# A change to a kernel

A Trainium2 kernel in raw Bass. Each change is traced through the code before it is run; then its result is given, and at the end why.

## The inputs

From the reference program:

~~~python
kernel_name = 'mk_seq_postln_d2_jaxref_r8_47fc44'
~~~

The reference program's inputs, by name, type and shape:

~~~text
L0_attn_hidden_states: float32 [4, 256, 256]
L0_attn_Wq: float32 [3072, 256]
L0_attn_Wk: float32 [3072, 256]
L0_attn_Wv: float32 [2048, 256]
L0_attn_Wo: float32 [256, 2048]
L0_ffn_W1: float32 [1024, 256]
L0_ffn_W2: float32 [256, 1024]
L0_ffn_W3: float32 [1024, 256]
L1_attn_norm1_w: float32 [256]
L1_attn_wq: float32 [256, 128]
L1_attn_wk: float32 [256, 128]
L1_attn_wv: float32 [256, 256]
L1_attn_w_ig: float32 [256, 8]
L1_attn_b_ig: float32 [8]
L1_attn_w_fg: float32 [256, 8]
L1_attn_b_fg: float32 [8]
L1_attn_w_og: float32 [256, 256]
L1_attn_mh_w: float32 [256]
L1_attn_w_out: float32 [256, 256]
L1_attn_norm2_w: float32 [256]
L1_attn_w_gate: float32 [256, 1024]
L1_attn_w_up: float32 [256, 1024]
L1_attn_w_down: float32 [1024, 256]
L1_ffn_w_gate: int8 [256, 1024]
L1_ffn_w_up: int8 [256, 1024]
L1_ffn_w_down: int8 [1024, 256]
L1_ffn_s_gate: float32 [1024]
L1_ffn_s_up: float32 [1024]
L1_ffn_s_down: float32 [256]
~~~

## The kernel

This version passes the check below. Parts that the changes do not touch are left out, as marked.

~~~python
import math
import numpy as np
import concourse.bass as bass
from concourse import mybir
from contextlib import ExitStack
F32 = mybir.dt.float32
F32R = mybir.dt.float32r
I8 = mybir.dt.int8
ACT = mybir.ActivationFunctionType
ALU = mybir.AluOpType
AX = mybir.AxisListType
P = 128
B, S, D = 4, 256, 256
# ... lines 14 to 22 left out
RING = 5
# ... lines 24 to 27 left out
def attention(nc, keep, x_tok, x_T, w_att, w_ffn0, w2_raw, rope, ident_d, had_d):
# ... lines 29 to 31 left out
    both = keep["both"] = ExitStack()
# ... lines 33 to 36 left out
    with ExitStack() as ctx:
# ... lines 38 to 54 left out
        raw = sb("raw", [P, RING, PIECE], F32)
# ... lines 56 to 85 left out
        raw_in = [sem(f"raw_in{i}") for i in range(RING)]
# ... lines 87 to 159 left out
        def _(sp):
# ... lines 161 to 188 left out
            def load_second(i):
                sp.wait_ge(w_split, i + 1)
                sp.wait_ge(raw_in[i], 16)
                sp.dma_start(raw[:, i, :], w_att[0, :, RING + i, :]).then_inc(raw_in[i], 16)
# ... lines 193 to 211 left out
            def emit(s, k, g):
                last_group = k == 13 or k == 14
                pieces = FT if last_group else GP
                def load(i):
                    src = w_ffn0[:, i, :] if last_group else w_att[g + 1, :, i, :]
                    sp.dma_start(raw[:, i % RING, :], src).then_inc(raw_in[i % RING], 16)
                if k % 4 == 1:
                    for i in range(RING):
                        sp.wait_ge(w_split, GP * (g + 1) - RING + i + 1)
                        sp.wait_ge(raw_in[i], 32)
                        load(i)
                if k % 4 == 2:
                    for i in range(RING, pieces):
                        sp.wait_ge(w_split, GP * (g + 1) + i - RING + 1)
                        sp.wait_ge(raw_in[i % RING], 48)
# ... lines 227 to 241 left out
        def _(pe):
# ... lines 243 to 249 left out
            def project(out, p, toks):
                for c in range(2):
                    w = slice((2 * (p % 2) + c) * P, (2 * (p % 2) + c + 1) * P)
                    at = 2 * (p // 2)
                    last = three(out[:, c * S:(c + 1) * S], [(WBh[:, at + t, w], WBl[:, at + t, w]) for t in range(KT)],
                                 [(xTh[:, t, toks], xTl[:, t, toks]) for t in range(KT)])
                return last
            def rope_piece(s, k, p):
# ... lines 258 to 266 left out
                project(rope_bank(k, p), p, slice(b * S, b * S + S)).then_inc(rope_ready, 1)
# ... lines 268 to 285 left out
            def piece(s, k, p):
# ... lines 287 to 291 left out
                if p < 6:
                    last = project(out, p, slice(b * S, b * S + S))
# ... lines 294 to 461 left out
        def plan(text):
            return [(word[0], int(word[1:])) for word in text.split()]
# ... lines 464 to 466 left out
        def _(act):
# ... lines 468 to 494 left out
            def weight_piece(i, g, free):
                act.wait_ge(*free)
                act.wait_ge(raw_in[i % RING], 32 * g + 16 * (i // RING + 1))
                act.activation(weights(i, True), raw[:, i % RING, :], ACT.Copy).then_inc(w_hi, 1)
# ... lines 499 to 542 left out
            for what, i in START_ACT:
# ... lines 544 to 546 left out
                elif what == "w":
                    act.wait_ge(raw_in[i % RING], 16 * (i // RING + 1))
                    act.activation(weights(i, True), raw[:, i % RING, :], ACT.Copy).then_inc(w_hi, 1)
# ... lines 550 to 567 left out
        def _(dve):
# ... lines 569 to 664 left out
            for what, i in START_DVE:
# ... lines 666 to 669 left out
                elif what == "w":
                    dve.wait_ge(w_hi, i + 1)
                    dve.tensor_tensor(weights(i, False), raw[:, i % RING, :], weights(i, True).bitcast(F32),
# ... lines 673 to 692 left out
        def _(pool):
# ... lines 694 to 707 left out
            def split_piece(n, i):
                pool.wait_ge(w_hi, n + 1)
                pool.tensor_tensor(weights(i, False), raw[:, i % RING, :], weights(i, True).bitcast(F32),
# ... lines 711 to 796 left out
def layers(nc, keep, wl_d, wg_d, bg_d, cols_d, mask_d, wm_d, w8_d, sdown_d, out_d):
    xTh, xTl, WBh, WBl, xres, ident, stage, QKh, QKl = (
        keep[k] for k in ("xTh", "xTl", "WBh", "WBl", "xres", "ident", "stage", "QKh", "QKl"))
    with keep["both"], ExitStack() as ctx:
# ... lines 801 to 814 left out
        raw = sb("raw2", [P, RING, PIECE])
# ... lines 816 to 852 left out
        OUTS = pb("OUTS", (P, 2, 512))
        TB, X = keep["TB"], keep["X"]
        names = """wl_in wg_in small_in consts_set wg_hi wg_split wl_hi wl_split int8_in int8_done wm_hi wm_split
            ln_stats ln_aggr ln_var rstd_ready x_new ssq_ready ms_ready rms_ready xs_ready xs_copied
            xt_ready xt_hi xt_split x_added scaled stored
            bgs_ready qk_ready qk_hi qk_split vog_ready v_taken og_ready gates_ready gates_tanh sp_ready
            chain_step m_ready nm_ready m_out masked_rows rows_ready gcol_ready enm_ready
            st_ready e_ready c_ready pv_ready vt_ready back_ready taken abs_ready nn_ready n2_ready n2_squared sq_ready msq_ready hv_ready
            hsc_ready hs_ready ho_ready hoT_ready hoT_hi hoT_split wo_ready x1_ready x1_mid""".split()
        s_ = {n: sem("l_" + n) for n in names}
# ... lines 863 to 865 left out
        wm_in = [sem(f"l_wm_in{i}") for i in range(RING)]
# ... lines 867 to 909 left out
        def act_ssq(act, k, c):
            x_done, read = settle(act, (N_LN[1] if k == 1 else 0) + c + 1, N_T[k] + c)
            act.wait_ge(s_["x_new" if k == 1 else "x1_ready"], x_done)
            act.wait_ge(s_["xt_ready"], read)
            for t in range(TT):
                last = act.activation(xs[:, t, :], rms_src(k)[:, c, t, :], ACT.Square, accum_out=ssq[:, t:t + 1])
            last.then_inc(s_["ssq_ready"], 1)
# ... lines 917 to 929 left out
        def pe_T(pe, k, c):
            n = N_T[k] + c
            if k in N_RMS:
                pe.wait_ge(s_["xs_ready"], N_RMS[k] + c + 1)
            elif k == 3:
                pe.wait_ge(s_["xs_copied"], c + 1)
            else:
                pe.wait_ge(s_["x_new"], N_LN[k] + c + 1)
            if not (isinstance(n, int) and n == 0):
                pe.wait_ge(s_["xt_split"], n)
            for f in range(KT):
                for t in range(TT):
                    src = xs[:, t, f * P:(f + 1) * P] if k else res_v[:, c, t, f * P:(f + 1) * P]
                    last = pe.transpose(TB[:, f * S + t * P:f * S + (t + 1) * P], src, ident[:, :])
            last.then_inc(s_["xt_ready"], 1)
# ... lines 945 to 997 left out
        def ffn_pe(pe, kind, first_hook=None, second_hook=None):
# ... lines 999 to 1052 left out
            def hook(k, c, ht):
                if k == 0 and ht == 4:
                    pe_T(pe, 0, B - 2)
                if ht == t_step(kind, k):
                    pe_T(pe, k, c)
# ... lines 1058 to 1064 left out
        def ffn_act(act, kind, first_hook=None, second_hook=None):
# ... lines 1066 to 1081 left out
            def hook(k, c, ht):
                if k == 0 and ht == 5:
                    act_hi(act, 0, B - 2)
                if ht == 3 and k in N_RMS:
                    act_ssq(act, k, c)
# ... lines 1087 to 1110 left out
                u, y = UG[ht % 4][:, S:2 * S], gb[:, ht % 2, 0:S]
                if kind == 2:
                    dve.scalar_tensor_tensor(y, u, cols[:, C_SU + ht:C_SU + ht + 1], ga[:, ht % 2, 0:S],
                                             ALU.mult, ALU.mult).then_inc(q["gated"], 1)
                else:
                    dve.tensor_tensor(y, u, ga[:, ht % 2, 0:S], ALU.mult).then_inc(q["gated"], 1)
            def lo(c, ht):
                dve.wait_ge(q["f_hi"], FT * c + ht + 1)
                dve.tensor_tensor(fl[:, ht, :], gb[:, ht % 2, 0:S], fh[:, ht, :].bitcast(F32),
                                  ALU.subtract).then_inc(q["f_lo"], 1)
            def step(c, ht, first):
                gate(c, ht, first)
                if ht:
                    lo(c, ht - 1)
                elif not first:
                    lo(c - 1, FT - 1)
            chunks(dve, kind, step, lambda k, c, ht: dve_hook(dve, kind, k, c, ht), first_hook, second_hook)
            lo(B - 1, FT - 1)
        PAIRS = HM // 2
        def stack(c, i):
            return WI[:, 3 * c + i, :]
        heads_v = OUTS[:, :, :].rearrange("p t (h n) -> p t h n", h=HM)[:, :, :, 0:DH + 1]
        gate_sums = [bank[0:2 * 32, i * S:(i + 1) * S] for bank in (X[:, :], OUTS[:, 1, :]) for i in range(2)]
        hraw_v = hraw[:, :, :].rearrange("p t (h n) -> p t h n", h=HM)
        def mlp_place(i, hi):
            if i < FT:
                return (WBh if hi else WBl)[:, i, :]
            at = slice(2 * (i - FT), 2 * (i - FT) + 2)
            return (WDh if hi else WDl)[:, at, :].rearrange("p a d -> p (a d)")
        KIND_OF = {1: 0, 3: 1, 4: 2}
        def dve_hook(dve, kind, k, c, ht):
            late = kind == 2 and k == BEFORE[2]
            if k == 0 and ht == 1:
                dve_apply(dve, 0, B - 2)
            if k == 0 and ht == 5:
                dve_lo(dve, 0, B - 2)
            if ht == (0 if late else 2) and k in KIND_OF:
                add_out(dve, KIND_OF[k], c)
            if ht == (4 if late or k == 4 else 2) and k != 2:
                dve_stats(dve, k, c)
            if ht == (6 if late or k == 4 else 3) and k != 2:
                dve_apply(dve, k, c)
            if ht == 4 and k in N_RMS:
                dve_xs(dve, k, c)
            if k in N_T and t_step(kind, k) is not None and ht == t_step(kind, k) + 1:
                dve_lo(dve, k, c)
        def ffn_pool(pool, kind, extra=None):
            def one(k, c):
                if k != 2:
                    pool_ln(pool, k, c)
                if k in N_RMS:
                    pool_rms(pool, k, c)
            if kind:
                one(BEFORE[kind], B - 1)
            with pool.Fori(1, B) as c:
                one(AFTER[kind], c - 1)
                if extra:
                    extra(c)
        block = ctx.enter_context(nc.Block())
        @block.sync
        def _(sp):
            sp.dma_start(cols[:, :], cols_d).then_inc(s_["small_in"], 16)
            sp.dma_start(bg[:, :], bg_d).then_inc(s_["small_in"], 16)
            sp.dma_start(mask[:, :], mask_d).then_inc(s_["small_in"], 16)
            sp.dma_start(sdown[:, :], sdown_d.broadcast_to([P, D])).then_inc(s_["small_in"], 16)
            sp.dma_start(stage1[:, 0:2 * KT * WIDE], wg_d).then_inc(s_["wg_in"], 16)
            sp.dma_start(raw[:, :, :], wl_d).then_inc(s_["wl_in"], 16)
            for i in range(RING):
                sp.wait_ge(s_["wl_split"], i + 1)
                sp.dma_start(raw[:, i, :], wm_d[:, i, :]).then_inc(wm_in[i], 16)
            def m_first(quarter):
                at = slice(2 * quarter, 2 * quarter + 2)
                sp.dma_start(A[0][:, at, :], scr_m[0:1, at, :].broadcast_to([P, 2, S + P])).then_inc(quarter_in[quarter], 16)
            def m_rows(c, half):
                at = slice(4 * half, 4 * half + 4)
                if c > 1:
                    sp.wait_ge(s_["e_ready"], HM * (c - 2) + 4 * half + 4)
                sp.dma_start(A[c % 2][:, at, :], scr_m[c:c + 1, at, :].broadcast_to([P, 4, S + P])).then_inc(a_half[c % 2][half], 16)
            def more(lo_, hi_):
                for i in range(lo_, hi_):
# ... lines 1191 to 1197 stand in the diff
            sp.dma_start(out_rows[:, S:S + P], M[:, P:S]).then_inc(s_["m_out"], 16)
# ... lines 1199 to 1205 stand in the diff
            sp.wait_ge(s_["wm_split"], 12)
            sp.dma_start(raw8_words, w8_d).then_inc(s_["int8_in"], 16)
            with sp.Fori(0, B - 1) as c:
                sp.wait_ge(s_["x_new"], N_LN[4] + c + 1)
                sp.dma_start(out_d.rearrange("(c t p) d -> c p t d", p=P, t=TT)[c], res_v[:, c, :, :]).then_inc(s_["stored"], 16)
            for t in range(TT):
                sp.wait_ge(s_["x_new"], N_LN[4] + B + t)
                sp.dma_start(out_d.rearrange("(c t p) d -> c p t d", p=P, t=TT)[B - 1, :, t, :],
                             res_v[:, B - 1, t, :]).then_inc(s_["stored"], 16)
            sp.wait_ge(s_["stored"], 16 * (B + 1))
        @block.tensor
        def _(pe):
            ffn_pe(pe, 0)
            def six(out, lhs, rhs):
                for t in range(KT):
                    pe.matmul(out, lhs[t][0], rhs[t][0], start=(t == 0), stop=False)
                    pe.matmul(out, lhs[t][0], rhs[t][1], start=False, stop=False)
                    last = pe.matmul(out, lhs[t][1], rhs[t][0], start=False, stop=(t == KT - 1))
                return last
            def x_parts(c):
                return [(xh_v[:, t, c, :], xl_v[:, t, c, :]) for t in range(KT)]
            def project_gates(c, n=1):
                pe.wait_ge(s_["xt_split"], N_T[1] + c + n)
                if c == 0:
                    pe.wait_ge(s_["wg_split"], 1)
                    pe.wait_ge(s_["x_added"], N_ADD[3])
                out = X[0:2 * 32, :] if n == 2 else gate_sums[c]
                for t in range(KT):
                    for i, (w, x) in enumerate(((WGh, xh_v), (WGh, xl_v), (WGl, xh_v))):
                        last = pe.matmul(out, w[:, t, :], x[:, t, c:c + n, :], start=(t == 0 and i == 0),
                                         stop=(t == KT - 1 and i == 2))
                last.then_inc(s_["gates_ready"], 1)
            def project_part(c, i, which=range(2)):
                if c == 0:
                    pe.wait_ge(s_["wl_split"], LP - 1)
                else:
                    pe.wait_ge(s_["qk_split"], 2 * c - 1 + i)
                for n in which:
                    w = slice((2 * i + n) * P, (2 * i + n + 1) * P)
                    last = six(UG[i][:, n * S:(n + 1) * S], [(WLh[:, t, w], WLl[:, t, w]) for t in range(KT)],
                               x_parts(c))
                if which[-1] == 1:
                    last.then_inc(s_["qk_ready"], 1)
            def project_vog(c, t):
                if c:
                    pe.wait_ge(s_["og_ready"], 2 * (c - 1) + t + 1)
                rows = slice(t * P, (t + 1) * P)
                six(UG[2 + t][:, :], [(xh_v[:, f, c, rows], xl_v[:, f, c, rows]) for f in range(KT)],
                    [(WLh[:, 2 + f, :], WLl[:, 2 + f, :]) for f in range(KT)]).then_inc(s_["vog_ready"], 1)
            def project(c):
                project_part(c, 0)
                project_part(c, 1)
                project_vog(c, 0)
                project_vog(c, 1)
            def rows_T():
                pe.wait_ge(s_["nm_ready"], 1)
                for i, row in enumerate((gr, nm)):
                    for t in range(TT):
                        at = (2 * i + t) * P
                        last = pe.transpose(X[:, at:at + P], row[:, t * P:(t + 1) * P], ident[:, :])
                last.then_inc(s_["rows_ready"], 1)
            def scores(c, h):
                r, n = slice(32 * (h % 4), 32 * (h % 4) + 32), (h // 4) * S
                if h == 0:
                    pe.wait_ge(s_["qk_split"], 2 * B if c == 0 else 2 * (c + 1))
                if c or h >= 2:
                    pe.wait_ge(s_["c_ready"], HM * c + h - 1)
                bank = UG[h % 2]
                for keys, q, out in ((n, slice(n, n + S), bank[:, 0:S]), (n + P, slice(n + P, n + S), bank[:, S:S + P])):
                    pe.matmul(out, stack(c, 1)[r, keys:keys + P], stack(c, 0)[r, q], start=True, stop=False)
                    last = pe.matmul(out, stack(c, 2)[r, keys:keys + P], stack(c, 0)[r, q], start=False, stop=True)
                last.then_inc(s_["st_ready"], 1)
            def values(c, pair):
                two = (2 * pair, 2 * pair + 1)
                pe.wait_ge(s_["c_ready"], HM * c + 2 * pair + 2)
                if c == 0 and pair == 0:
                    pe.wait_ge(s_["og_ready"], TT * B)
                if c or pair >= 2:
                    pe.wait_ge(s_["vt_ready"], HM // 2 * c + pair - 1)
                w = [weight_buf[(HM * c + h) % 4] for h in two]
                out = [UG[2 + pair % 2][i * 64:i * 64 + DH + 1, 0:S] for i in range(2)]
                for i, h in enumerate(two):
                    pe.matmul(out[i][:, 0:P], V1[:, c, 0, h, :], w[i][:, 0:P], start=True, stop=True)
                for i, h in enumerate(two):
                    pe.matmul(out[i][:, P:S], V1[:, c, 0, h, :], w[i][:, P:S], start=True, stop=False)
                for i, h in enumerate(two):
                    pe.matmul(out[i][:, P:S], V1[:, c, 1, h, :], w[i][:, S:S + P], start=False,
                              stop=True).then_inc(s_["pv_ready"], 1)
            def back(c, pair):
                pe.wait_ge(s_["vt_ready"], HM // 2 * c + pair + 1)
                if c and pair == 0:
                    pe.wait_ge(s_["taken"], c)
                for t in range(TT):
                    last = pe.transpose(OUTS[:, t, pair * P:pair * P + PAIR], gt[0:PAIR, pair % 2, t * P:(t + 1) * P],
                                        ident[0:PAIR, 0:PAIR])
                last.then_inc(s_["back_ready"], 1)
            def heads_T(c):
                pe.wait_ge(s_["ho_ready"], c + 1)
                if c:
                    pe.wait_ge(s_["x1_ready"], c)
                else:
                    pe.wait_ge(s_["enm_ready"], 1)
                for f in range(KT):
                    for t in range(TT):
                        last = pe.transpose(X[:, f * S + t * P:f * S + (t + 1) * P], ho[:, t, f * P:(f + 1) * P],
                                            ident[:, :])
                last.then_inc(s_["hoT_ready"], 1)
            def project_out(c):
                pe.wait_ge(s_["hoT_split"], c + 1)
                if c == 0:
                    pe.wait_ge(s_["wl_split"], LP)
                for t in range(TT):
                    rows = slice(t * P, (t + 1) * P)
                    last = six(X[:, t * D:(t + 1) * D], [(hTh[:, f, rows], hTl[:, f, rows]) for f in range(KT)],
                               [(WLh[:, 4, f * D:(f + 1) * D], WLl[:, 4, f * D:(f + 1) * D]) for f in range(KT)])
                last.then_inc(s_["wo_ready"], 1)
            def keep_busy(n):
                for _ in range(n):
                    pe.matmul(TB[:, :], WLh[:, 1, 0:P], WLh[:, 2, :], start=True, stop=True)
            def heads(c):
                if c == 0:
                    scores(0, 0)
                    scores(0, 1)
                    keep_busy(4)
                for pair in range(PAIRS):
                    if pair + 1 < PAIRS:
                        scores(c, 2 * pair + 2)
                        scores(c, 2 * pair + 3)
                    elif c + 1 < B:
                        scores(c + 1, 0)
                        scores(c + 1, 1)
                    if pair == 2 and c >= 2:
                        project_out(c - 2)
                    if (c, pair) in ((2, 0), (2, 1), (3, 0)):
                        keep_busy(1)
                    values(c, pair)
                    if pair:
                        back(c, pair - 1)
                    elif c:
                        back(c - 1, PAIRS - 1)
                    if pair == 0 and c >= 2:
# ... lines 1347 to 1363 stand in the diff
            rows_T()
            project(3)
            for c in range(B):
                heads(c)
            def finish_heads(k, c, ht):
                if ht == 0:
                    back(3, PAIRS - 1)
                if ht == 1:
                    heads_T(2)
                    pe_T(pe, 2, 1)
                if ht == 2:
                    project_out(2)
                if ht == 5:
                    heads_T(3)
                if ht == 6:
                    pe_T(pe, 2, 2)
                if ht == 7:
                    project_out(3)
            def finish_last(ht):
                if ht == 2:
                    pe_T(pe, 2, 3)
            ffn_pe(pe, 1, finish_heads, finish_last)
            def turn_last(ht):
                if ht == 0:
                    pe_T(pe, 3, 3)
            ffn_pe(pe, 2, None, turn_last)
        @block.scalar
        def _(act):
            ffn_act(act, 0)
            act.wait_ge(s_["wg_in"], 16)
            act.activation(WG_parts[0], wg_f, ACT.Copy).then_inc(s_["wg_hi"], 1)
            act.wait_ge(s_["small_in"], 16 * 4)
            act.activation(nn[:, 0:1], cols[:, C_LO:C_LO + 1], ACT.Exp)
            def evac_q(c):
                act.wait_ge(s_["qk_ready"], 2 * c + 1)
                if c:
                    act.wait_ge(s_["qk_split"], 2 * c - 1)
                act.activation(q_hi, UG[0][:, :], ACT.Copy).then_inc(s_["qk_hi"], 1)
            def evac_k(c):
                act.wait_ge(s_["qk_ready"], 2 * c + 2)
                act.activation(stack(c, 1), UG[1][:, :], ACT.Copy,
                               scale=cols[:, C_SIGN:C_SIGN + 1]).then_inc(s_["qk_hi"], 1)
            def evac_og(c):
                for t in range(TT):
                    act.wait_ge(s_["v_taken"], 2 * c + t + 1)
                    act.activation(og_v[:, c, t, :], UG[2 + t][:, D:2 * D], ACT.Tanh, scale=0.5).then_inc(s_["og_ready"], 1)
            def gates_tanh(c):
                act.wait_ge(s_["gates_ready"], max(c, 1))
                if c == 0:
                    act.wait_ge(s_["bgs_ready"], 1)
                for n in range(2):
                    at = slice(32 * n, 32 * n + 32)
                    last = act.activation(gt[32 * c:32 * c + 32, n, :], gate_sums[c][at, :], ACT.Tanh, scale=1.0 / CAP,
                                          bias=bgs[at, n:n + 1])
                last.then_inc(s_["gates_tanh"], 1)
            def gates_exp():
                act.wait_ge(s_["gates_tanh"], B)
                act.activation(gt[:, 1, :], gt[:, 1, :], ACT.Exp, scale=-CAP).then_inc(s_["gates_tanh"], 1)
            def gates_log():
                act.wait_ge(s_["gates_tanh"], B + 1)
                act.activation(gt[:, 1, :], gt[:, 1, :], ACT.Ln, bias=1.0).then_inc(s_["sp_ready"], 1)
            def exp_nm():
                act.wait_ge(s_["gcol_ready"], 1)
                act.activation(enm[:, :, :], X[:, S:2 * S].rearrange("p (t h) -> p t h", t=TT),
                               ACT.Exp).then_inc(s_["enm_ready"], 1)
            def decay(c, h):
                if h % 2 == 0:
                    act.wait_ge(s_["masked_rows"], HM // 2 * c + h // 2 + 1)
                if c or h >= 4:
                    act.wait_ge(s_["c_ready"], HM * c + h - 3)
                e, a, at = decay_buf[(HM * c + h) % 4], A[c % 2], 32 * c + h
                act.activation(e[:, 0:S], a[:, h, 0:S], ACT.Exp, scale=-1.0, bias=gcol[:, 0, at:at + 1])
                act.activation(e[:, S:S + P], a[:, h, S:S + P], ACT.Exp, scale=-1.0,
                               bias=gcol[:, 1, at:at + 1]).then_inc(s_["e_ready"], 1)
            def take_pair(c, pair):
                act.wait_ge(s_["pv_ready"], HM * c + 2 * pair + 2)
                if c or pair >= 2:
                    act.wait_ge(s_["back_ready"], HM // 2 * c + pair - 1)
                act.activation(gt[0:PAIR, pair % 2, :], UG[2 + pair % 2][0:PAIR, 0:S], ACT.Copy).then_inc(s_["vt_ready"], 1)
            def take(c):
                act.wait_ge(s_["back_ready"], HM // 2 * (c + 1))
                if c:
                    act.wait_ge(s_["ho_ready"], c)
                act.activation(hraw_v, heads_v, ACT.Copy).then_inc(s_["taken"], 1)
            def squares(c):
                act.wait_ge(s_["taken"], c + 1)
                if c:
                    act.wait_ge(s_["hoT_ready"], c)
                for t in range(TT):
                    last = act.activation(ho[:, t, :].rearrange("p (h n) -> p h n", h=HM),
                                          hraw_v[:, t, :, 0:DH], ACT.Square, scale=math.sqrt(4.0 / DH))
                last.then_inc(s_["sq_ready"], 1)
            def hoT(c):
                act.wait_ge(s_["hoT_ready"], c + 1)
                if c:
                    act.wait_ge(s_["wo_ready"], c)
                for f in range(KT):
                    last = act.activation(hTh[:, f, :], X[:, f * S:(f + 1) * S], ACT.Copy,
                                          scale=cols[:, C_MH + f:C_MH + f + 1])
                last.then_inc(s_["hoT_hi"], 1)
            def mlp_hi(lo_, hi_):
                for i in range(lo_, hi_):
                    act.wait_ge(wm_in[i % RING], 16 * (i // RING + 1))
# ... lines 1467 to 1498 stand in the diff
            decay(0, 1)
            evac_og(3)
            decay(0, 2)
            decay(0, 3)
            for c in range(B):
                for pair in range(PAIRS):
                    if pair:
                        take_pair(c, pair - 1)
                    elif c:
                        take_pair(c - 1, PAIRS - 1)
                    if pair == 1 and c:
                        take(c - 1)
                    if pair == 1 and c >= 2:
                        hoT(c - 2)
                    if pair == 1 and c:
                        squares(c - 1)
                    for u in (HM * c + 2 * pair + 4, HM * c + 2 * pair + 5):
                        if u < HM * B:
                            decay(u // HM, u % HM)
                    if pair == 2 and c >= 3:
                        act_hi(act, 2, c - 3)
                    if pair == 3 and c >= 2:
                        act_ssq(act, 2, c - 2)
            take_pair(3, PAIRS - 1)
            def finish_heads(k, c, ht):
                if ht == 0:
                    take(3)
                    hoT(2)
                    squares(3)
                if ht == 2:
                    act_hi(act, 2, 1)
                if ht == 4:
                    act_ssq(act, 2, 2)
                if ht == 6:
                    hoT(3)
                if ht == 7:
                    act_hi(act, 2, 2)
            def finish_last(ht):
                if ht == 0:
                    act_ssq(act, 2, 3)
                if ht == 3:
                    act_hi(act, 2, 3)
            ffn_act(act, 1, finish_heads, finish_last)
            def round_last(ht):
                if ht == 1:
                    act_hi(act, 3, 3)
            ffn_act(act, 2, None, round_last)
        @block.vector
        def _(dve):
            dve.wait_ge(keep["out_ready"], SLOTS)
            for t, bank in enumerate((X, TB)):
                dve.tensor_tensor(res_v[:, B - 1, t, :], bank[:, 0:D], res_v[:, B - 1, t, :], ALU.add)\
                    .then_inc(keep["acc_done"], 1)
            dve.wait_ge(keep["acc_done"], SLOTS - 1 + TT)
            dve.memset(ones[:, :], 1.0).then_inc(s_["consts_set"], 1)
            dve.memset(mhalf[:, :], -0.5).then_inc(s_["consts_set"], 1)
            dve.memset(V1[:, :, :, :, DH:DH + 1], 1.0).then_inc(s_["consts_set"], 1)
            dve_stats(dve, 0, B - 2)
            ffn_dve(dve, 0)
            dve.wait_ge(s_["wg_hi"], 1)
            dve.tensor_tensor(WG_parts[1], wg_f, WG_parts[0].bitcast(F32), ALU.subtract).then_inc(s_["wg_split"], 1)
            dve.wait_ge(s_["small_in"], 64)
            dve.tensor_scalar(bgs[:, :], bg[:, :], 1.0 / CAP, None, ALU.mult).then_inc(s_["bgs_ready"], 1)
            def chain():
                dve.wait_ge(s_["sp_ready"], 1)
                dve.wait_ge(s_["consts_set"], 3)
                dve.tensor_tensor_scan(cumS[:, :], ones[:, :], gt[:, 1, :], 0.0, ALU.mult, ALU.add).then_inc(s_["chain_step"], 1)
                dve.wait_ge(s_["chain_step"], 1)
                dve.scalar_tensor_tensor(gr[:, :], gt[:, 0, :], CAP, cumS[:, :], ALU.mult, ALU.add).then_inc(s_["chain_step"], 1)
                dve.wait_ge(s_["chain_step"], 2)
                dve.tensor_tensor_scan(M[:, :], ones[:, :], gr[:, :], -BIG, ALU.mult, ALU.max).then_inc(s_["m_ready"], 1)
                dve.wait_ge(s_["m_ready"], 1)
                dve.tensor_tensor(nm[:, :], cumS[:, :], M[:, :], ALU.subtract).then_inc(s_["nm_ready"], 1)
            def split_q(c):
                dve.wait_ge(s_["qk_hi"], 2 * c + 1)
                dve.scalar_tensor_tensor(stack(c, 0), UG[0][:, :], cols[:, C_LO:C_LO + 1], q_hi.bitcast(F32),
                                         ALU.mult, ALU.subtract).then_inc(s_["qk_split"], 1)
            def split_k(c):
                dve.wait_ge(s_["qk_hi"], 2 * c + 2)
                dve.scalar_tensor_tensor(stack(c, 2), UG[1][:, :], cols[:, C_SIGN:C_SIGN + 1],
                                         stack(c, 1).bitcast(F32), ALU.mult, ALU.subtract).then_inc(s_["qk_split"], 1)
            def take_v(c, t):
                dve.wait_ge(s_["vog_ready"], 2 * c + t + 1)
                dve.tensor_copy(V1[:, c, t, :, 0:DH], UG[2 + t][:, 0:D].rearrange("p (h n) -> p h n", h=HM))\
                    .then_inc(s_["v_taken"], 1)
            def split(c):
                split_q(c)
                split_k(c)
                for t in range(TT):
                    take_v(c, t)
            def mask_rows(c, quarter):
                if c == 0:
                    dve.wait_ge(quarter_in[quarter], 16)
                else:
                    dve.wait_ge(a_half[c % 2][quarter // 2], 16 if c == 1 else 32)
                a = A[c % 2][:, 2 * quarter:2 * quarter + 2, :].rearrange("p h (b n) -> p h b n", n=P)[:, :, 0:3:2, :]
                m = mask[:, :].rearrange("p (a b n) -> p a b n", a=1, b=1).broadcast_to([P, 2, 2, P])
                dve.tensor_tensor(a, a, m, ALU.add).then_inc(s_["masked_rows"], 1)
            def weigh(c, h):
                dve.wait_ge(s_["st_ready"], HM * c + h + 1)
                dve.wait_ge(s_["e_ready"], HM * c + h + 1)
                u = HM * c + h
                if u >= 4:
                    dve.wait_ge(s_["pv_ready"], u - 3)
                dve.scalar_tensor_tensor(weight_buf[u % 4], UG[h % 2][:, 0:384], 1.0 / math.sqrt(DQ), decay_buf[u % 4],
                                         ALU.mult, ALU.mult).then_inc(s_["c_ready"], 1)
            def head_sums(c):
                dve.wait_ge(s_["taken"], c + 1)
                if c == 0:
                    dve.wait_ge(s_["enm_ready"], 1)
                if c:
                    dve.wait_ge(s_["n2_ready"], c)
                nn_v, sums = nn[:, :].rearrange("p (t h) -> p t h", t=TT), hraw_v[:, :, :, DH]
                dve.scalar_tensor_tensor(nn_v, sums, -1.0, enm[:, :, 32 * c:32 * c + HM], ALU.mult,
                                         ALU.max).then_inc(s_["abs_ready"], 1)
                dve.wait_ge(s_["abs_ready"], c + 1)
                dve.scalar_tensor_tensor(nn_v, sums, 1.0, nn_v, ALU.mult, ALU.max).then_inc(s_["nn_ready"], 1)
                dve.wait_ge(s_["sq_ready"], c + 1)
                if c:
                    dve.wait_ge(s_["hv_ready"], c)
                dve.tensor_reduce(msq[:, :].rearrange("p (t h) -> p t h", t=TT),
                                  ho[:, :, :].rearrange("p t (h n) -> p t h n", h=HM), axis=AX.X,
                                  op=ALU.add).then_inc(s_["msq_ready"], 1)
            def norm_b(c):
                dve.wait_ge(s_["hsc_ready"], c + 1)
                for t in range(TT):
                    sc = hsc[:, t * HM:(t + 1) * HM].rearrange("p (h n) -> p h n", n=1).broadcast_to([P, HM, DH])
                    last = dve.tensor_tensor(ho[:, t, :].rearrange("p (h n) -> p h n", h=HM), hraw_v[:, t, :, 0:DH], sc,
                                             ALU.mult)
                last.then_inc(s_["hs_ready"], 1)
                dve.wait_ge(s_["hs_ready"], c + 1)
                dve.wait_ge(s_["og_ready"], 2 * c + 2)
                dve.scalar_tensor_tensor(ho[:, :, :], og_v[:, c, :, :], 1.0, ho[:, :, :], ALU.add,
                                         ALU.mult).then_inc(s_["ho_ready"], 1)
            def hoT(c):
                dve.wait_ge(s_["hoT_hi"], c + 1)
                for f in range(KT):
                    last = dve.scalar_tensor_tensor(hTl[:, f, :], X[:, f * S:(f + 1) * S], cols[:, C_MH + f:C_MH + f + 1],
                                                    hTh[:, f, :].bitcast(F32), ALU.mult, ALU.subtract)
                last.then_inc(s_["hoT_split"], 1)
            def add_heads(c):
                dve.wait_ge(s_["wo_ready"], c + 1)
                dve.tensor_tensor(x1_v[:, c, :, :], X[:, :].rearrange("p (t d) -> p t d", t=TT), res_v[:, c, :, :],
# ... lines 1642 to 1653 stand in the diff
            split(2)
            dve.wait_ge(s_["rows_ready"], 1)
            dve.tensor_copy(gcol[:, :, :], X[:, 0:S].rearrange("p (t h) -> p t h", t=TT)).then_inc(s_["gcol_ready"], 1)
            split_q(3)
            mask_rows(0, 0)
            split_k(3)
            mask_rows(0, 1)
            take_v(3, 0)
            take_v(3, 1)
            for c in range(B):
                for pair in range(PAIRS):
                    weigh(c, 2 * pair)
                    weigh(c, 2 * pair + 1)
                    if c == 0 and pair == 0:
                        mask_rows(0, 2)
                        mask_rows(0, 3)
                    if pair == 0 and c >= 2:
                        norm_b(c - 2)
                    if pair == 1 and c >= 3:
                        dve_xs(dve, 2, c - 3)
                    if pair == 2 and c >= 2:
                        hoT(c - 2)
                    if pair == 2 and c:
                        head_sums(c - 1)
                    if pair == 3 and c >= 3:
                        dve_lo(dve, 2, c - 3)
                    if pair == 3 and c >= 2:
                        add_heads(c - 2)
                    if c == 0 and pair in (1, 2):
                        mask_rows(1, pair - 1)
                    if c == 0 and pair == 3:
                        mask_rows(1, 2)
                        mask_rows(1, 3)
                    if c in (1, 2):
                        mask_rows(c + 1, pair)
            def finish_heads(k, c, ht):
                if ht == 0:
                    hoT(2)
                if ht == 1:
                    head_sums(3)
                if ht == 2:
                    dve_lo(dve, 2, 1)
                if ht == 3:
                    add_heads(2)
                if ht == 4:
                    norm_b(3)
                if ht == 5:
                    dve_xs(dve, 2, 2)
                if ht == 6:
                    hoT(3)
                if ht == 7:
                    dve_lo(dve, 2, 2)
                    add_heads(3)
            def finish_last(ht):
                if ht == 1:
                    dve_xs(dve, 2, 3)
                if ht == 3:
                    dve_lo(dve, 2, 3)
            norm_b(2)
            dve_xs(dve, 2, 1)
            ffn_dve(dve, 1, finish_heads, finish_last)
            def split_last(ht):
                if ht == 1:
                    dve_lo(dve, 3, 3)
            ffn_dve(dve, 2, None, split_last)
            dve.wait_ge(ffn_sems[2]["down"], FT * B)
            dve.wait_ge(s_["x_added"], N_ADD[4] + B - 1)
            l = N_LN[4] + B - 1
            sums = 2 * l
            for t in range(TT):
                dve.tensor_tensor(xs[:, t, :], OUTS[:, t, 0:D], sdown[:, :], ALU.mult).then_inc(s_["scaled"], 1)
                dve.wait_ge(s_["scaled"], B + t)
                dve.tensor_tensor(res_v[:, B - 1, t, :], xs[:, t, :], res_v[:, B - 1, t, :], ALU.add)\
                    .then_inc(s_["x_added"], 1)
                dve.wait_ge(s_["x_added"], N_ADD[4] + B + t)
                dve.bn_stats(stats[:, t, :], res_v[:, B - 1, t, :]).then_inc(s_["ln_stats"], 1)
                dve.wait_ge(s_["ln_stats"], sums + t + 1)
                dve.bn_aggr(mv[:, t, :], stats[:, t, :]).then_inc(s_["ln_aggr"], 1)
            for t in range(TT):
                dve.wait_ge(s_["rstd_ready"], l + t + 1)
# ... lines 1734 to 1736 left out
        def _(pool):
# ... lines 1738 to 1768 left out
            def split_mlp(lo_, hi_):
                for i in range(lo_, hi_):
                    pool.wait_ge(s_["wm_hi"], i + 1)
                    pool.tensor_tensor(mlp_place(i, False), raw[:, i % RING, :], mlp_place(i, True).bitcast(F32),
# ... lines 1773 to 1817 left out
        both = np.stack([gate.reshape(D, FT, P), up.reshape(D, FT, P)], 2)
# ... lines 1819 to 1879 left out
~~~

## The check

Each version is built for the chip and then run in the instruction-level simulator with its race detector on. The run must end, and the outputs must be finite and agree with the reference within bounds. A version can fail by a data race, a semaphore race, a deadlock, NaN or inf, wrong values, a read of memory that it has not written, or a refusal by the build. The simulator fills memory that was never written with NaN and refuses most reads of bytes that still belong to an earlier tile.

## Change 1, to the kernel above

~~~diff
--- before.py
+++ after.py
@@ -1191,7 +1191,7 @@
                     sp.wait_ge(s_["wm_split"], i - RING + 1)
                     sp.wait_ge(wm_in[i % RING], 16 * (i // RING))
                     sp.dma_start(raw[:, i % RING, :], wm_d[:, i, :]).then_inc(wm_in[i % RING], 16)
-            more(RING, 9)
+            more(RING, 12)
             sp.wait_ge(s_["m_ready"], 1)
             out_rows = scr_m.rearrange("c h n -> (c h) n")
             sp.dma_start(out_rows[:, 0:S], M[:, :]).then_inc(s_["m_out"], 16)
@@ -1199,7 +1199,6 @@
             sp.wait_ge(s_["m_out"], 32)
             for quarter in range(4):
                 m_first(quarter)
-            more(9, 12)
             for c in range(1, B):
                 for half in range(2):
                     m_rows(c, half)
@@ -1347,17 +1346,13 @@
                         heads_T(c - 2)
                     if pair == 1 and c >= 3:
                         pe_T(pe, 2, c - 3)
-            project_part(0, 0)
-            project_part(0, 1)
+            project(0)
             project_gates(0, 2)
-            project_vog(0, 0)
+            pe_T(pe, 1, B - 1)
             project_gates(2)
-            project_vog(0, 1)
-            pe_T(pe, 1, B - 1)
             project_part(1, 0)
-            project_part(1, 1, range(1))
+            project_part(1, 1)
             project_gates(3)
-            project_part(1, 1, range(1, 2))
             project_vog(1, 0)
             project_vog(1, 1)
             project(2)
@@ -1467,32 +1462,31 @@
                     if i == 0:
                         act.wait_ge(ffn_sems[0]["down"], FT * B)
                     act.activation(mlp_place(i, True), raw[:, i % RING, :], ACT.Copy).then_inc(s_["wm_hi"], 1)
-            mlp_hi(0, 2)
+            mlp_hi(0, 5)
+            act_ssq(act, 1, 3)
             evac_q(0)
-            mlp_hi(2, 3)
             evac_k(0)
-            mlp_hi(3, 4)
-            act_ssq(act, 1, 3)
-            for c in range(3):
-                gates_tanh(c)
+            gates_tanh(0)
             act_hi(act, 1, 3)
+            gates_tanh(1)
             evac_og(0)
+            gates_tanh(2)
             evac_q(1)
-            mlp_hi(4, 5)
+            mlp_hi(5, 6)
+            evac_k(1)
+            mlp_hi(6, 7)
             gates_tanh(3)
             gates_exp()
-            evac_k(1)
             gates_log()
-            mlp_hi(5, 6)
+            mlp_hi(7, 8)
             evac_og(1)
+            mlp_hi(8, 9)
             evac_q(2)
-            mlp_hi(6, 7)
+            mlp_hi(9, 10)
             evac_k(2)
-            mlp_hi(7, 9)
+            mlp_hi(10, 12)
             evac_og(2)
-            mlp_hi(9, 10)
             exp_nm()
-            mlp_hi(10, 12)
             evac_q(3)
             evac_k(3)
             decay(0, 0)
@@ -1642,12 +1636,9 @@
                                   ALU.add).then_inc(s_["x1_ready"], 1)
             add_out(dve, 0, 3)
             dve_stats(dve, 1, 3)
-            split_q(0)
             dve_apply(dve, 1, 3)
-            split_k(0)
             dve_xs(dve, 1, 3)
-            take_v(0, 0)
-            take_v(0, 1)
+            split(0)
             dve_lo(dve, 1, 3)
             split(1)
             chain()
~~~

### Trace

1. The diff, in order.
- SP: `more(RING, 9)` becomes `more(RING, 12)` ahead of the M stores, and the later `more(9, 12)` goes. This touches `raw2` slots, `wm_in` and `wm_split`.
- PE: `project(0)` replaces the interleaved parts. The order becomes q/k/vog of chunk 0, `project_gates(0, 2)`, `pe_T(pe, 1, 3)`, `project_gates(2)`, both parts of chunk 1 whole, then `project_gates(3)`. This touches UG, X, TB and OUTS bank 1.
- ACT: `mlp_hi(0, 5)` comes first, then `act_ssq(act, 1, 3)`. `act_hi(act, 1, 3)` now precedes `gates_tanh(1)` and `gates_tanh(2)`, and later `mlp_hi` groups shift.
- DVE: `split(0)` runs as one block after `dve_xs(dve, 1, 3)`.

2. SP ring. For i = 5 the wait is `wm_split` >= 1 and `wm_in[0]` >= 16. For i = 9 it is `wm_split` >= 5 and `wm_in[4]` >= 16. For i = 11 it is `wm_split` >= 7 and `wm_in[1]` >= 32, from `16 * (i // RING)`. Each load has the same guards as before, so no slot is overwritten early. The M stores now wait behind `wm_split` 7. That needs `wm_hi` 7, which ACT issues in `mlp_hi(6, 7)`, before `gates_tanh(3)`, so it does not need M. The consumer `mlp_hi(10, 12)` needs loads 10 and 11, which no longer sit behind `m_ready`. Pool's call order is left out, so whether Pool reaches split 7 without needing M cannot be read.

3. ACT start. `mlp_hi(0, 5)` needs `wm_in[4]` >= 16, and SP issues that load after `s_["wl_split"], i + 1`, that is 5. Could the fifth `wl` split depend on `act_ssq(act, 1, 3)`, now behind it? PE waits for `LP - 1` before projecting and for `LP` only in `project_out`, so the fifth may be late. Its producer lies in omitted lines. This remains unsettled and supports no finding.

4. q/k evacuation. `evac_q(0)` needs `qk_ready` 1 from `project_part(0, 0)`. `split_q(0)` gives `qk_split` 1 and `split_k(0)` gives 2. `project_part(1, 0)` waits for 2·1−1+0 = 1, and `project_part(1, 1)` for 2. UG[0] and UG[1] are therefore read before being rewritten. `evac_q(1)` waits for `qk_split` 1 before replacing `q_hi`. Issuing both halves of part (1,1) together keeps the single increment under `which[-1] == 1`, giving `qk_ready` 4.

5. V and output gate. `project_vog(0, t)` gives `vog_ready` 1 and 2. `take_v` gives `v_taken`, and `evac_og(0)` reads the same bank only after `v_taken` t+1. `project_vog(1, t)` waits for `og_ready` t+1. DVE's `split(0)` needs only `project(0)` and ACT's q/k evacuations. Both ACT evacuations come before `act_hi`, so no cycle arises here.

6. Transpose of chunk 3. `pe_T(pe, 1, 3)` waits for `xs_ready` N_RMS[1]+4, from `dve_xs` ahead of `split(0)`, and `xt_split` N_T[1]+3. Moving it before `project_gates(2)` changes no target, because that call also needs `xt_split` N_T[1]+2+1. It writes TB and not X, where the chunk 0 and 1 gates are.

7. Gate sums. `gate_sums` places chunks 0 and 1 in X, and chunks 2 and 3 in columns 0:256 and 256:512 of `OUTS[:, 1, :]`. `OUTS` has 512 fp32 per t, so chunks 2 and 3 share one 2 KiB bank, both on partitions 0:64. PE's `project_gates(3)` writes that bank. ACT's `gates_tanh(2)` reads it after `gates_ready` >= 2. Is there a wait that puts the read before the write?

8. `project_gates(3)` itself waits only for `xt_split` N_T[1]+4. In the old order ACT ran `for c in range(3): gates_tanh(c)` and then `act_hi(act, 1, 3)`. The chunk 3 low split in `dve_lo(dve, 1, 3)` follows the high part, so `xt_split` N_T[1]+4 implied a finished `gates_tanh(2)`, given ScalarE's strict FIFO. The bodies of `act_hi` and `dve_lo` are omitted. Their `xt_hi` and `xt_split` roles are inferred from the semaphore names and from the subtract-after-high pattern elsewhere.

9. In the new order ACT runs `act_hi(act, 1, 3)`, `gates_tanh(1)`, `evac_og(0)`, `gates_tanh(2)`, `evac_q(1)`. The split of chunk 3 can complete while `gates_tanh(2)` is still queued. The other PE waits before `project_gates(3)` are `qk_split` 1 and 2, which follow `evac_q(0)` and `evac_k(0)`, both earlier than `gates_tanh(2)`. PE does not wait for `og_ready` until `project_vog(1, 0)`, which comes after `project_gates(3)`. It never waits on `gates_tanh` here. Nothing orders the pair.

10. Is different columns enough? The Trainium skill's PSUM page says TensorE writing and ScalarE reading one bank × quadrant at once raises a collision even at disjoint columns, and that guarding must be by bank × quadrant. Partitions 0:64 cover the same two quadrants on both sides. The kernel serialises such pairs elsewhere: `exp_nm` waits for `gcol_ready` although DVE reads other columns of X. The twelve matmuls of `project_part(1, 0)` and the twelve of `project_part(1, 1)` may delay the write in practice, but they give no ordering.

11. X gates. `gates_tanh(0)` and `gates_tanh(1)` read X, and the next PE writer of X is `rows_T`, after `nm_ready`. That depends on `chain` and `sp_ready`, hence on `gates_tanh` B+2. This closes through `act.wait_ge(s_["gates_tanh"], B)`.

12. Weighing. The SP ring, q/k, V and X accesses close on printed waits. Deadlock through the fifth `wl` split rests on unseen Pool lines. The removed edge between `gates_tanh(2)` and `project_gates(3)` in OUTS bank 1 shows in the printed order. The likely first failure is a PSUM bank conflict reported as a data race, unless the checker judges only accesses that overlap in time and the 24 matmuls hide it.

Verdict before the run: it fails with a data race (chance of passing: 27 in 100).

### Result

The version failed with a data race.

~~~text
PsumBankConflict: PSUM bank conflict (core 0): PE WRITE(OUTS) and the earlier Activation READ(OUTS) both use PSUM bank 7, partitions 0-31, and nothing orders them: the earlier instruction is Activation instruction #671 and engine PE is only synchronized with Activation instructions through #666.
Prior Instruction I-6703 : ACT Activation wait:S[l_gates_ready]>=2 out=[dt.float32@gt_set+32768:[[512, 32], [1, 256]]] in=[dt.float32@OUTS_set+512:[[1024, 32], [1, 256]], dt.float32@bgs_set:[[2, 32], [1, 1]], 0.06666666666666667, 0] func=ActivationFunctionType.Tanh 
Current Instruction I-4998 :  PE Matmult wait:S[l_xt_split]>=6 out=[dt.float32@OUTS_set+768:[[1024, 64], [1, 256]]] in=[dt.float32r@xTh_set+768:[[2048, 128], [1, 256]], dt.float32r@WI_set+5888:[[6144, 128], [1, 64]]] start_tensor_calc=True stop_tensor_calc=False tile_size=(128, 64) tile_position=(0, 0) 
~~~

## Trying a fix

Steps 7 to 9 found this. PE instruction I-4998, waiting for `l_xt_split` 6, writes `OUTS_set+768`, the chunk 3 gates. Activation I-6703, #671, is `gates_tanh(2)` reading `OUTS_set+512`. PE is synchronized only through #666, so `project_gates(3)` needs `gates_tanh` 3.

~~~diff
--- before.py
+++ after.py
@@ -1229,4 +1229,6 @@
                     pe.wait_ge(s_["wg_split"], 1)
                     pe.wait_ge(s_["x_added"], N_ADD[3])
+                if c == 3:
+                    pe.wait_ge(s_["gates_tanh"], 3)
                 out = X[0:2 * 32, :] if n == 2 else gate_sums[c]
                 for t in range(KT):
~~~

The third `gates_tanh` increment comes from `gates_tanh(2)`; the fourth needs `gates_ready` 3, which PE gives only after this wait, so the count is exact. Everything ACT runs before `gates_tanh(2)` needs only earlier PE work: `project(0)`, both earlier gate calls and `pe_T(pe, 1, B - 1)`. No cycle shows. The remaining risk is a hidden fault, chiefly Pool's unseen order against the longer SP wait before the M stores. Chance of passing: 85 in 100.

The patched version passed the check.

The run confirms that the wait ends the conflict and that no deadlock or second fault shows in the simulator; the patched version was not run on a chip. It cures the fault. PE issues in order, so the wait holds back chunk 3's gate matmuls and also what follows them, such as `project_vog(1, 0)`, until `gates_tanh(2)` has ended; the moves of the change stay. "needs only earlier PE work" leaves out SP's loads behind `wl_split` 5 for `mlp_hi(0, 5)` and DVE's `take_v` for `evac_og(0)`. No other printed place needs the wait.

## Why change 1 failed

The Trainium skill's PSUM page gives the deciding rule: two engines must be ordered per bank and quadrant, even at disjoint columns.

Before the change, ACT ran `gates_tanh(0)` to `gates_tanh(2)` ahead of `act_hi(act, 1, 3)`, so PE's wait for the split of chunk 3 most likely covered the read; the bodies that carry that chain are left out. A chip could be harmed: an overlap raises `PSUM_COLLISION` and mostly corrupts the read. Whether the two overlap in time there was not run.

The trace in hindsight. Steps 7 to 9 decided it, and step 10 supplied the rule. Step 11 is false in "hence on `gates_tanh` B+2": four `gates_tanh` calls and `gates_exp` add up to B+1 = 5, and `gates_log` increments `sp_ready` instead. Its conclusion about X stands. Step 9's list of the other PE waits before `project_gates(3)` is incomplete: `project_part(0, 0)` also waits for `wl_split`, the gate calls for `xt_split`, `wg_split` and `x_added`, and `pe_T(pe, 1, B - 1)` for `xs_ready` and `xt_split`. By the message none of PE's waits reaches `gates_tanh(2)`, so the step's conclusion holds.

Step 8 rested on left-out bodies of `act_hi` and `dve_lo`. `gates_tanh(1)` and `evac_og(0)` issue 2 activations each after `act_hi`, so the message's bound fits if `act_hi` ends there, which is likely. Step 12's doubt whether the checker judges only overlap in time is settled: the message objects that "nothing orders them".

The doubts in steps 2 and 3 about Pool's order and the fifth `wl` split rested on left-out lines. The patched version keeps those moves and passed, so they cause no deadlock in the simulator.

To carry over. When an instruction that feeds another engine's wait is moved ahead of PSUM reads or writes, check which of that engine's later accesses to the same bank and quadrant had relied on the wait to cover them, disjoint columns included.
